# A change to a kernel

A Trainium2 kernel in raw Bass. Each change is traced through the code before it is run; then its result is given, and at the end why.

## The inputs

From the reference program:

~~~python
kernel_name = 'mk_vit_tower_d1_tok_img1024_r4_1ed54f'
~~~

The reference program's inputs, by name, type and shape:

~~~text
x: float32 [64, 3, 224, 224]
L0_tok_W: float32 [768, 256]
L0_attn_in_w: float32 [256, 256]
L0_attn_in_b: float32 [256]
L0_attn_mod_w1: float32 [256, 1024]
L0_attn_mod_b1: float32 [1024]
L0_attn_mod_w2: float32 [1024, 256]
L0_attn_mod_b2: float32 [256]
L0_attn_kernel: float32 [256, 64]
L0_attn_out_w: float32 [256, 256]
L0_attn_out_b: float32 [256]
L0_ffn_base_W: float32 [256, 256]
L0_ffn_base_b: float32 [256]
L0_ffn_shared_A: float32 [16, 256]
L0_ffn_shared_B: float32 [256, 16]
L0_ffn_routed_A: float32 [6, 16, 256]
L0_ffn_routed_B: float32 [6, 256, 16]
L0_ffn_router_W: float32 [6, 256]
L0_ffn_router_b: float32 [6]
~~~

## The kernel

This version passes the check below. Parts that the changes do not touch are left out, as marked.

~~~python
from collections import namedtuple
from contextlib import ExitStack
import numpy as np
import concourse.bass as bass
from concourse import mybir
F32 = mybir.dt.float32
F32R = mybir.dt.float32r
I32 = mybir.dt.int32
ACT = mybir.ActivationFunctionType
ALU = mybir.AluOpType
AX_X = mybir.AxisListType.X
P = 128
IMAGES, CHANNELS, SIDE, PATCH = 64, 3, 224, 16
GRID = SIDE // PATCH
N_TOK = GRID * GRID
FLAT = CHANNELS * PATCH * PATCH
DIM = 256
HID = 1024
TAPS = 64
EXPERTS, RANK = 6, 16
ROUTED = EXPERTS * RANK
ROUTE_COLS = ROUTED + EXPERTS
WIDE = DIM + ROUTE_COLS
LN_EPS = 1e-5
GATE_EPS = 1e-6
PAIR = 2
GROUPS = IMAGES // PAIR
GT = PAIR * N_TOK
KT = FLAT // P
DH = DIM // P
HC = HID // P
HALF = N_TOK // 2
NF = HALF + 1
NFP = NF + 1
BANK = 512
TILE = 128
TILES = 3
N_TILES = IMAGES * N_TOK // TILE
# ... lines 39 to 41 left out
Y_TILES = 5
Y_RING = Y_TILES * TILE
# ... lines 44 to 50 left out
GATE_STEPS = 25
RANGE_STEPS = 7
EXP_STEPS = 14
IN, UP, TURN_GATED, OUT, DOWN = (0, 1), (2, 3, 4, 5, 6, 8, 9, 10), 7, 11, (12, 13)
USES = 14
QUAD = 4
QUADS = (tuple(range(N_TILES - 2 * QUAD, N_TILES - QUAD)), tuple(range(N_TILES - QUAD, N_TILES)))
# ... lines 58 to 64 left out
    done = 0
    while done < n:
        at = (start + done) % ring
# ... lines 68 to 72 left out
def tower_program(nc: bass.Bass, x_first, x_second, x_rest, tok_w, in_w, w1, w2, taps_t, out_w, base_wt,
# ... lines 74 to 76 left out
    with ctx:
        def sb(name, shape, dt=F32):
            return ctx.enter_context(nc.sbuf_tensor(name, shape, dt))
        def sem(name):
            return ctx.enter_context(nc.semaphore(name))
# ... lines 82 to 87 left out
        outw_h, outw_l = pair("outw", [P, DH, DIM])
# ... lines 89 to 91 left out
        inverse = sb("inverse", [NF, 2, NFP])
        spec_k = sb("spec_k", [NF, 2, PAIR * DIM])
        ident = sb("ident", [P, P])
# ... lines 95 to 112 left out
        folded = sb("folded", [P, DH, 2, PAIR, NFP])
        fold_h, fold_l = pair("fold", [NF, 2, PAIR * DIM])
        prod = sb("prod", [P, 2, PAIR * DIM])
        spec_y = sb("spec_y", [P, 2, PAIR * DIM])
        y_h, y_l = pair("y", [P, DH, Y_RING])
# ... lines 118 to 124 left out
        gated = norm1[:, :, 0:ROUTED]
# ... lines 126 to 138 left out
        quad_rooms = [gate_room(
# ... lines 140 to 147 left out
        outw_f = flat_patches[:, bias_end:outw_end].rearrange("p (k n) -> p k n", k=DH)
        wide_f = flat_patches[:, outw_end:wide_f_end].rearrange("p (k n) -> p k n", k=DH)
        routedb_f = flat_patches[0:ROUTED + 1, wide_f_end:wide_f_end + DIM]
        quad_tokens = gelu[:, :, :].rearrange("p k t -> p (k t)")
        quad_x2 = [quad_tokens[:, q * DH * BANK:(q + 1) * DH * BANK].rearrange("p (k t) -> p k t", k=DH)
                   for q in range(2)]
        quad_gated = [quad_tokens[0:ROUTED + 1, (2 * DH + q) * BANK:(2 * DH + q + 1) * BANK] for q in range(2)]
# ... lines 155 to 160 stand in the diff
        turn = ctx.enter_context(nc.psum_tensor("turn", [P, 2, BANK], F32))
        rows_ps = ctx.enter_context(nc.psum_tensor("rows_ps", [P, 3, BANK], F32))
        rows_flat = rows_ps[:, :, :].rearrange("p b n -> p (b n)")
        def bank(i, use):
            return rotating[:, (USES * i + use) % 3]
        round_routes = rows_ps[:, :, DIM:WIDE]
        quad_out = ((rows_ps[:, 2], bank(GROUPS, OUT)), (rotating[:, 1], rotating[:, 2]))
# ... lines 168 to 176 stand in the diff
        second_in = sem("second_in")
        weight_in = {n: sem(n + "_in") for n in ("in_w", "w1", "w2", "dft", "route", "out_w", "routedb", "base")}
        ident_in = sem("ident_in")
# ... lines 180 to 187 left out
        quad_ones_row = sem("quad_ones_row")
        quad_weights = sem("quad_weights")
# ... lines 190 to 206 left out
        pe_idft = sem("pe_idft")
# ... lines 208 to 214 left out
        act_quad_norm = sem("act_quad_norm")
        act_quad_x2 = sem("act_quad_x2")
        act_quad_exp = sem("act_quad_exp")
        act_quad_gated = sem("act_quad_gated")
        dve_quad_h = sem("dve_quad_h")
        dve_quad_norm = sem("dve_quad_norm")
# ... lines 221 to 227 stand in the diff
        pe_quad_turned = sem("pe_quad_turned")
        pe_quad_ffn = sem("pe_quad_ffn")
        act_x1_hi = sem("act_x1_hi")
# ... lines 231 to 234 left out
        act_y_sin = sem("act_y_sin")
# ... lines 236 to 245 left out
        dve_spec = sem("dve_spec")
        dve_y = sem("dve_y")
# ... lines 248 to 250 left out
        dve_gate = sem("dve_gate")
        gate_done = sem("gate_done")
# ... lines 253 to 280 left out
        half = HID // 2
# ... lines 282 to 359 left out
        def _(pool):
# ... lines 361 to 384 left out
            def fold(g, m):
# ... lines 386 to 390 left out
                        pool.wait_ge(pad_zero, 1)
                fwd = modulated[:, m, :, 1:NF]
                back = modulated[:, m, :, N_TOK - 1:N_TOK - NF:-1]
# ... lines 394 to 399 stand in the diff
                pool.tensor_tensor(wide_f, wide_h[:, :, :].bitcast(F32), wide_l[:, :, :].bitcast(F32), ALU.add)\
                    .then_inc(quad_weights, 1)
                pool.tensor_tensor(routedb_f, routedb_h[:, :].bitcast(F32), routedb_l[:, :].bitcast(F32), ALU.add)\
                    .then_inc(quad_weights, 1)
            pool.memset(gated_h[ROUTED:ROUTED + 1, :].bitcast(F32), 1.0).then_inc(ones_row, 1)
            pool.memset(gated_l[ROUTED:ROUTED + 1, :].bitcast(F32), 0.0).then_inc(ones_row, 1)
# ... lines 406 to 432 left out
            pool.wait_ge(gate_done, last - 1)
            gelu_lo(last, 0)
            gelu_lo(last, 1)
            fold(last, 0)
# ... lines 437 to 442 stand in the diff
                act.wait_ge(weight_in[n], 32 if n == "dft" else 16 * len(splits[n]))
                if n == "base":
                    act.wait_ge(base_sum, DH)
                for src, waiting, hi, lo in splits[n]:
                    ins = act.activation(hi, waiting, ACT.Copy)
                ins.then_inc(weight_hi, 1)
            def patches_hi(r):
                act.wait_ge(patches_in, 16 * (r - 1))
                act.wait_ge(pe_embed, 2 * r)
                for k in range(KT):
                    act.activation(patches_h[:, k, :], patches[:, k, :], ACT.Copy).then_inc(act_patches_hi, 1)
            def normalise(r, e):
                act.wait_ge(dve_ln, LN_STEPS * (e + 1))
                which = 1 if r == 1 else 0
                for t in range(len(intake_tiles(r))):
                    if r == 0:
                        ps = rows_ps[:, t, 0:DIM]
                    elif r == 1:
                        ps = rotating[:, t, 0:DIM]
                    else:
                        ps = rows_flat[:, t * DIM:(t + 1) * DIM]
# ... lines 464 to 472 left out
            def project(g):
                for m in range(DH):
# ... lines 475 to 480 left out
                    act.activation(x_proj[:, m, :], bank(g + 1, IN[m])[:, 0:GT], ACT.Identity,
                                   bias=in_bias[:, m:m + 1]).then_inc(act_in, 1)
            def gelu_tile(g, k):
# ... lines 484 to 490 left out
                act.activation(gelu[:, k, :], bank(g + 1, UP[k])[:, 0:GT], ACT.Gelu,
                               bias=b1_bias[:, k:k + 1]).then_inc(act_gelu, 1)
            def gelu_hi(g, j):
                act.wait_ge(act_gelu, HC * g + 2 * j + 2)
                act.activation(gelu_h[:, 2 * j:2 * j + 2, :], gelu[:, 2 * j:2 * j + 2, :], ACT.Copy)\
                    .then_inc(act_gelu_hi, 1)
# ... lines 497 to 502 stand in the diff
                    act.activation(y_sin[:, m], inverted[:, m, :, 1, 0:NF], ACT.Copy).then_inc(act_y_sin, 1)
            def y_hi(g):
                for m in range(DH):
                    act.wait_ge(dve_y, DH * g + m + 1)
                    for off, at, n in ring_spans(g * GT, GT, Y_RING):
# ... lines 508 to 519 left out
            def last_y_hi():
                off, at, n = next(ring_spans((GROUPS - 1) * GT, GT, Y_RING))
                for m in range(DH):
                    act.wait_ge(dve_y, DH * (GROUPS - 1) + m + 1)
                    act.activation(y_h[:, m, at:at + n], y[:, m].rearrange("p i t -> p (i t)")[:, off:off + n],
                                   ACT.Copy).then_inc(act_y_hi, 1)
            def quad_normalise(q, ts):
                act.wait_ge(dve_ln, LN_STEPS * (GROUPS + q + 2))
                for t in ts:
                    ins = act.activation(quad_norm(t), h_sb[:, QUADS[q][t] % H_SLOTS, :], ACT.Identity,
# ... lines 530 to 539 stand in the diff
                act.activation(room.wide[:, 1].rearrange("p t e -> p (t e)"),
                               room.wide[:, 0].rearrange("p t e -> p (t e)"), ACT.Exp).then_inc(act_quad_exp, 1)
            def first_quad_gated_out():
                act.wait_ge(pe_quad_turned, 1)
                act.activation(quad_gated[0][0:ROUTED, :], rotating[0:ROUTED, 2, :], ACT.Copy)\
                    .then_inc(act_quad_gated, 1)
            def last_quad_gated_out():
                act.wait_ge(pe_quad_turned, 2)
                act.activation(quad_gated[1][0:ROUTED, 0:2 * TILE], quad_turned[1][0], ACT.Copy)\
                    .then_inc(act_quad_gated, 1)
# ... lines 550 to 622 left out
            gelu_hi(last, 2)
            gelu_tile(last, 6)
            gelu_tile(last, 7)
# ... lines 626 to 640 stand in the diff
        def _(dve):
            def first_rounds_lo():
                for n in range(KT // CHUNK):
                    ks = slice(n * CHUNK, (n + 1) * CHUNK)
                    dve.wait_ge(tok_w_hi, n + 1)
                    dve.tensor_tensor(tokw_l[:, ks, :], tokw_wait[n], tokw_h[:, ks, :].bitcast(F32),
                                      ALU.subtract).then_inc(tok_w_lo, 1)
# ... lines 648 to 686 left out
            def stats1(r):
                for t in range(len(intake_tiles(r))):
                    if r == 0:
                        dve.wait_ge(pe_embed, 2)
                        ps = rows_ps[:, t, 0:DIM]
                    elif r == 1:
                        dve.wait_ge(pe_embed, 4)
                        ps = rotating[:, t, 0:DIM]
                    else:
                        dve.wait_ge(pe_embed, 2 * r + (2 if t == 2 else 1))
                        ps = rows_flat[:, t * DIM:(t + 1) * DIM]
                    ins = dve.bn_stats(bn[:, 1 if r == 1 else 0, t, :], ps)
                return ins
            def stats2(d, which):
                dve.wait_ge(dve_h2, 2 * d + 2)
# ... lines 702 to 708 stand in the diff
                    done[0] += 1
                    ins.then_inc(dve_ln, 1)
                    if wait:
                        dve.wait_ge(dve_ln, LN_STEPS * e + done[0])
                link(stats)
                mean_m2 = mean_var[:, norms, 0:n]
                link(dve.tensor_reduce(mean_m2, bn[:, norms, 0:n].rearrange("p w t (x f) -> p w t f x", x=2)
                                       [:, :, :, 1:3, :], AX_X, ALU.add), wait=False)
                diff, within, between = tmp(12), tmp(13), tmp(14)
                link(dve.tensor_tensor(diff, bn[:, norms, 0:n, 1], bn[:, norms, 0:n, 4], ALU.subtract))
                link(dve.tensor_scalar(within, mean_m2[:, :, :, 1], 1.0 / DIM, LN_EPS, ALU.mult, ALU.add),
                     wait=False)
# ... lines 721 to 726 left out
                link(dve.tensor_tensor(tmp(4), guess, guess, ALU.mult))
                link(dve.scalar_tensor_tensor(out=tmp(5), in0=tmp(4), scalar=-RSQRT_K1, in1=v, op0=ALU.mult,
                                              op1=ALU.mult))
                link(dve.scalar_tensor_tensor(out=r1, in0=tmp(5), scalar=RSQRT_K1 * RSQRT_K2, in1=guess,
                                              op0=ALU.add, op1=ALU.mult))
# ... lines 732 to 739 stand in the diff
                                              op1=ALU.mult))
                link(dve.scalar_tensor_tensor(out=tmp(1), in0=mean_m2[:, :, :, 0], scalar=-0.5, in1=r,
                                              op0=ALU.mult, op1=ALU.mult))
                assert done[0] == LN_STEPS
# ... lines 744 to 755 left out
            def over_experts(a, n):
                return a.rearrange("p (t a) -> p t a", a=1).broadcast_to([P, n, EXPERTS])
            def gate_range(e, routes, room):
                n = room.n
                small = lambda c: room.small[:, c]
                wide = lambda c: room.wide[:, c].rearrange("p t e -> p (t e)")
# ... lines 762 to 796 left out
            def gate(before, routes, room):
                n = room.n
                small = lambda c: room.small[:, c]
                wide = lambda c: room.wide[:, c].rearrange("p t e -> p (t e)")
                done = [0]
                def link(ins):
                    done[0] += 1
                    ins.then_inc(dve_gate, 1)
                    dve.wait_ge(dve_gate, before + done[0])
                dve.wait_ge(dve_gate, before)
                link(dve.tensor_reduce(small(1), room.wide[:, 1], AX_X, ALU.add))
                link(dve.reciprocal(small(2), small(1)))
                gates = room.wide[:, 2]
                link(dve.tensor_tensor(gates, room.wide[:, 1], over_experts(small(2), n), ALU.mult))
                e4 = [P, n, EXPERTS, EXPERTS]
                other = gates.rearrange("p t (a e) -> p t a e", a=1).broadcast_to(e4)
                own = gates.rearrange("p t (e a) -> p t e a", a=1).broadcast_to(e4)
                link(dve.tensor_tensor(room.cmp[:, 0], other, own, ALU.subtract))
                flat = lambda c: room.cmp[:, c].rearrange("p t e f -> p (t e f)")
                link(dve.tensor_tensor(flat(1), flat(0), room.thr, ALU.is_gt))
                link(dve.tensor_reduce(room.wide[:, 3], room.cmp[:, 1], AX_X, ALU.add))
                link(dve.scalar_tensor_tensor(out=wide(4), in0=wide(3), scalar=1.5, in1=wide(2), op0=ALU.is_lt,
                                              op1=ALU.mult))
                link(dve.tensor_reduce(small(3), room.wide[:, 4], AX_X, ALU.add))
                link(dve.tensor_scalar(small(4), small(3), GATE_EPS, None, ALU.add))
                link(dve.reciprocal(small(5), small(4)))
                link(dve.tensor_tensor(room.wide[:, 5], room.wide[:, 4], over_experts(small(5), n),
                                       ALU.mult))
                assert done[0] == GATE_STEPS - EXP_STEPS
                hidden = routes[:, 0:n, 0:ROUTED].rearrange("p t (e r) -> p t e r", r=RANK)
                weight = room.wide[:, 5].rearrange("p t (e a) -> p t e a", a=1)\
                    .broadcast_to([P, n, EXPERTS, RANK])
                dve.tensor_tensor(room.gated.rearrange("p t (e r) -> p t e r", r=RANK), hidden, weight,
                                  ALU.mult).then_inc(gate_done, 1)
# ... lines 831 to 835 left out
            def modulate(g, m):
                dve.wait_ge(pe_w2, DH * g + m + 1)
                dve.wait_ge(act_in, DH * g + m + 1)
                if g > 0:
                    dve.wait_ge(pool_fold, DH * (g - 1) + m + 1)
                elif m == 0:
                    dve.wait_ge(const_in, 16 * CONST_LOADS)
                    dve.wait_ge(weight_lo, len(ORDER) - 1)
                dve.scalar_tensor_tensor(out=modulated[:, m, :, :].rearrange("p a t -> p (a t)"),
                                         in0=bank(g + 1, DOWN[m])[:, 0:GT], scalar=b2_bias[:, m:m + 1],
                                         in1=x_proj[:, m, :], op0=ALU.add, op1=ALU.mult).then_inc(dve_mod, 1)
# ... lines 847 to 859 left out
            def spectrum_of_y(g):
                dve.wait_ge(dve_spec, 3 * g + 1)
                dve.tensor_tensor(spec_y[0:NF, 0, :], spec_y[0:NF, 0, :], prod[0:NF, 0, :], ALU.subtract)\
                    .then_inc(dve_spec, 1)
                dve.tensor_tensor(spec_y[0:NF, 1, :], spec_y[0:NF, 1, :], prod[0:NF, 1, :], ALU.add)\
                    .then_inc(dve_spec, 1)
            def whole_y(g):
                for m in range(DH):
                    dve.wait_ge(act_y_sin, DH * g + m + 1)
                    dve.tensor_tensor(y[:, m, :, 0:NF], inverted[:, m, :, 0, 0:NF], y_sin[:, m], ALU.add)
                    dve.tensor_tensor(y[:, m, :, NF:N_TOK], inverted[:, m, :, 0, HALF - 1:0:-1],
                                      y_sin[:, m, :, HALF - 1:0:-1], ALU.subtract).then_inc(dve_y, 1)
# ... lines 872 to 894 left out
            def gated_lo(d, ps):
                n = len(output_tiles(d)) * TILE
                dve.wait_ge(act_gated_hi, d + 1)
                dve.tensor_tensor(gated_l[0:ROUTED, 0:n], ps[0:ROUTED, 0:n], gated_h[0:ROUTED, 0:n].bitcast(F32),
                                  ALU.subtract).then_inc(dve_gated_lo, 1)
            def last_fold():
                dve.wait_ge(dve_mod, DH * (GROUPS - 1) + 2)
                fwd = modulated[:, 1, :, 1:NF]
                back = modulated[:, 1, :, N_TOK - 1:N_TOK - NF:-1]
                dve.tensor_tensor(folded[:, 1, 0, :, 1:NF], fwd, back, ALU.add)
                dve.tensor_copy(folded[:, 1, 0, :, 0:1], modulated[:, 1, :, 0:1])
                dve.tensor_tensor(folded[:, 1, 1, :, 1:NF], fwd, back, ALU.subtract).then_inc(dve_last_fold, 1)
            def last_fold_lo():
                for x in range(2):
# ... lines 909 to 921 stand in the diff
                    dve.wait_ge(act_y_hi, DH * (GROUPS - 1) + m + 1)
                    dve.tensor_tensor(y_l[:, m, at:at + n], y[:, m].rearrange("p i t -> p (i t)")[:, off:off + n],
                                      y_h[:, m, at:at + n].bitcast(F32), ALU.subtract).then_inc(dve_y_lo, 1)
            def pair_slots(q, n):
                slot = QUADS[q][2 * n] % H_SLOTS
                return h_sb[:, slot:slot + 2, :]
            def quad_mixer(q, n, count):
                dve.wait_ge(pe_quad_out, 2 * q + count + 1)
                hs = pair_slots(q, n)
                dve.tensor_tensor(hs, quad_out[q][n].rearrange("p (t d) -> p t d", t=2), hs, ALU.add)\
                    .then_inc(dve_quad_h, 1)
            def quad_stats(q, n, count):
                dve.wait_ge(dve_quad_h, 2 * q + count + 1)
                for t in range(2):
                    ins = dve.bn_stats(bn[:, n, t, :], h_sb[:, QUADS[q][2 * n + t] % H_SLOTS, :])
                return ins
            def quad_normalise(q, ts):
                if q > 0:
                    dve.wait_ge(pe_quad_turn, DH * q)
                dve.wait_ge(dve_ln, LN_STEPS * (GROUPS + q + 2))
                for t in ts:
                    ins = dve.tensor_scalar(quad_norm(t), h_sb[:, QUADS[q][t] % H_SLOTS, :],
# ... lines 944 to 976 stand in the diff
                dve.wait_ge(pe_ffn, d + 1)
                hs = h_sb[:, slot, :]
                dve.tensor_tensor(hs, rows[:, 0, 0:DIM], hs, ALU.add).then_inc(dve_first_row, 1)
                hs = h_sb[:, slot + 1:slot + n, :]
                dve.tensor_tensor(hs, rows[:, 1:n, 0:DIM], hs, ALU.add).then_inc(dve_result, 1)
            first_rounds_lo()
            keep_h(0)
            stats = stats1(0)
            layer_norm_scales(0, stats, slice(0, 1), 3)
            keep_h(1)
            stats = stats1(1)
# ... lines 988 to 1038 left out
            gelu_lo(last, 3)
            finish(last - 2, rows_ps)
            whole_y(last - 1)
            y_lo(last - 1)
# ... lines 1043 to 1071 stand in the diff
                pe.matmul(ps, w_h, x_h, start=first, stop=False, skip_group_check=onto_read)
                pe.matmul(ps, w_h, x_l, start=False, stop=False, skip_group_check=onto_read)
                return pe.matmul(ps, w_l, x_h, start=False, stop=last, skip_group_check=onto_read)
            def embed_block(ps, high, low, t, k):
                toks = slice(t * TILE, (t + 1) * TILE)
# ... lines 1077 to 1143 left out
            def mlp_down(g, m, cs):
                if g == 0 and m == 0:
                    pe.wait_ge(w2_lo, 1)
                for c in cs:
                    if m == 0 and c in (0, 2):
                        pe.wait_ge(gelu_lo_early, 2 * g + c // 2 + 1)
                    elif m == 0 and c in (4, 6):
                        pe.wait_ge(gelu_lo_late, 2 * g + c // 2 - 1)
                    ins = mm3(bank(g + 1, DOWN[m])[:, 0:GT], w2_h[:, c, m * P:(m + 1) * P],
                              w2_l[:, c, m * P:(m + 1) * P], gelu_h[:, c, :], gelu_l[:, c, :],
                              c == 0, c == HC - 1)
                if cs[-1] == HC - 1:
                    ins.then_inc(pe_w2, 1)
            def base_route(d, rows, hi, lo):
                pe.wait_ge(dve_x2_lo, DH * d + DH)
                for t in range(len(output_tiles(d))):
                    toks = slice(t * TILE, (t + 1) * TILE)
# ... lines 1161 to 1164 left out
            def turn_gated(d, ps):
                pe.wait_ge(gate_done, d + 1)
# ... lines 1167 to 1169 left out
            def routed(d, rows):
                pe.wait_ge(dve_gated_lo, d + 1)
                if d == 0:
                    pe.wait_ge(ones_row, 2)
                for t in range(len(output_tiles(d))):
                    toks = slice(t * TILE, (t + 1) * TILE)
# ... lines 1176 to 1187 stand in the diff
                for t, tile in enumerate(QUADS[0]):
                    ins = mixer_out(tile, quad_place(quad_out[0], t))
# ... lines 1190 to 1219 stand in the diff
                    for c in range(DH):
# ... lines 1221 to 1243 stand in the diff
                        pe.wait_ge(pool_fold, DH * (GROUPS - 1) + 1)
                    else:
                        pe.wait_ge(dve_last_fold, 1)
# ... lines 1247 to 1256 left out
            def keep_clock(ps, n):
                for _ in range(n):
                    pe.matmul(ps[:, 0:BANK], w1_h[:, 0, 0:P], w1_h[:, 0, 0:BANK], start=True, stop=True)
# ... lines 1260 to 1273 left out
            def inverse_dft(g):
                pe.wait_ge(dve_spec, 3 * g + 3)
                for m in range(DH):
                    for img in range(PAIR):
                        c = img * DIM + m * P
                        for x in range(2):
# ... lines 1280 to 1285 stand in the diff
                    ins = mm3(ps, y_h[:, c, toks], y_l[:, c, toks], outw_h[:, c, :], outw_l[:, c, :],
                              c == 0, c == DH - 1)
                return ins
            def mixer_tiles(d, two, one):
                tiles = output_tiles(d)
                mixer_out(tiles[0], two[:, 0:DIM])
                mixer_out(tiles[1], two[:, DIM:2 * DIM]).then_inc(pe_out, 1)
                if len(tiles) == 3:
                    mixer_out(tiles[2], one).then_inc(pe_out, 1)
# ... lines 1295 to 1377 left out
            pe.wait_ge(act_gelu, HC * last + 3)
            turn_gated(last - 2, bank(GROUPS, TURN_GATED))
            pe.wait_ge(act_gelu, HC * last + 4)
            mlp_up(last, 5)
            pe.wait_ge(act_gelu, HC * last + 5)
            mlp_up(last, 6)
            routed(last - 2, rows_ps)
            mlp_up(last, 7)
            pe.wait_ge(act_gelu, HC * last + 7)
            mlp_down(last, 0, (0, 1))
# ... lines 1388 to 1425 stand in the diff
    cos, sin = np.cos(angle), np.sin(angle)
    sin[[0, HALF], :] = 0.0
    sin[:, [0, HALF]] = 0.0
    weight = np.where((f == 0) | (f == HALF), 1.0, 2.0) / N_TOK
    fwd = cos[:, :NF].copy()
    fwd[HALF] *= 0.5
    earlier = np.tril(np.ones((EXPERTS, EXPERTS)), -1) * -TINY
# ... lines 1433 to 1486 left out
~~~

## The check

Each version is built for the chip and then run in the instruction-level simulator with its race detector on. The run must end, and the outputs must be finite and agree with the reference within bounds. A version can fail by a data race, a semaphore race, a deadlock, NaN or inf, wrong values, a read of memory that it has not written, or a refusal by the build. The simulator fills memory that was never written with NaN and refuses most reads of bytes that still belong to an earlier tile.

## Change 1, to the kernel above

~~~diff
--- before.py
+++ after.py
@@ -155,6 +155,8 @@
         quad_ones = quad_tokens[ROUTED:ROUTED + 1, 2 * DH * BANK:(2 * DH + 2) * BANK]
         def quad_norm(t):
             return norm2[:, t, :] if t < TILES else x_proj[:, 0, 0:DIM]
+        def channels(spectrum, x, m):
+            return spectrum[0:NF, x, :].rearrange("p (i c) -> p i c", i=PAIR)[:, :, m * P:(m + 1) * P]
         y_sin = prod[:, :, :].rearrange("p a n -> p (a n)")[:, 0:DH * PAIR * NF]\
             .rearrange("p (m i t) -> p m i t", m=DH, i=PAIR)
         rotating = ctx.enter_context(nc.psum_tensor("rotating", [P, 3, BANK], F32))
@@ -168,9 +170,13 @@
         quad_turn = (rows_ps[:, 0:2], turn[:, :, :])
         quad_routes = [ps[:, 0:QUAD * ROUTE_COLS].rearrange("p (t c) -> p t c", t=QUAD)
                        for ps in (rows_ps[:, 2], rotating[:, 1])]
+        last_inverted = [ps.rearrange("p (i x t) -> p i x t", i=PAIR, x=2) for ps in (rows_ps[:, 1, :], turn[:, 1, :])]
+        last_y_sin = folded[:, :, :, :, :].rearrange("p m x i t -> p (m x i t)")[:, 0:DH * PAIR * NF]\
+            .rearrange("p (m i t) -> p m i t", m=DH, i=PAIR)
+        last_turn = [turn[:, n, :].rearrange("p (m t) -> p m t", m=DH) for n in range(2)]
         quad_base = ((rotating[:, 0], rows_ps[:, 0]), (turn[:, 0], turn[:, 1]))
         quad_turned = ((rotating[0:ROUTED, 2, 0:BANK // 2], rotating[0:ROUTED, 2, BANK // 2:BANK]),
-                       (rows_ps[0:ROUTED, 1, 0:BANK // 2], rotating[0:ROUTED, 1, 0:BANK // 2]))
+                       (rows_ps[0:ROUTED, 1, 0:BANK // 2], rotating[0:ROUTED, 2, 0:BANK // 2]))
         inverted = turn[:, :, :].rearrange("p m (i x t) -> p m i x t", i=PAIR, x=2)
         tok_w_in = [sem(f"tok_w_in{n}") for n in range(KT // CHUNK)]
         first_in = [sem(f"first_in{n}") for n in range(KT // CHUNK)]
@@ -221,7 +227,11 @@
         dve_quad_gated = sem("dve_quad_gated")
         dve_quad_result = sem("dve_quad_result")
         dve_last_fold = sem("dve_last_fold")
-        QUAD_GATE = GATE_STEPS - EXP_STEPS + 3
+        dve_half_spec = sem("dve_half_spec")
+        pool_half_spec = sem("pool_half_spec")
+        dve_quad_x2 = sem("dve_quad_x2")
+        dve_tile_gated = sem("dve_tile_gated")
+        QUAD_GATE = 11
         pe_quad_out = sem("pe_quad_out")
         pe_quad_turn = sem("pe_quad_turn")
         pe_quad_routes = sem("pe_quad_routes")
@@ -394,6 +404,12 @@
                 pool.tensor_tensor(folded[:, m, 0, :, 1:NF], fwd, back, ALU.add)
                 pool.tensor_copy(folded[:, m, 0, :, 0:1], modulated[:, m, :, 0:1])
                 pool.tensor_tensor(folded[:, m, 1, :, 1:NF], fwd, back, ALU.subtract).then_inc(pool_fold, 1)
+            def half_spectrum():
+                pool.wait_ge(quad_ones_row, 1)
+                pool.wait_ge(dve_half_spec, 1)
+                for x, op in ((0, ALU.subtract), (1, ALU.add)):
+                    pool.tensor_tensor(channels(spec_y, x, 0), channels(spec_y, x, 0), channels(prod, x, 0), op)\
+                        .then_inc(pool_half_spec, 1)
             def whole_weights():
                 pool.tensor_tensor(outw_f, outw_h[:, :, :].bitcast(F32), outw_l[:, :, :].bitcast(F32), ALU.add)\
                     .then_inc(quad_weights, 1)
@@ -437,6 +453,7 @@
             pool.wait_ge(gelu_lo_late, 2 * GROUPS)
             pool.wait_ge(pool_fold, DH * last + 1)
             pool.memset(quad_ones, 1.0).then_inc(quad_ones_row, 1)
+            half_spectrum()
         @block.scalar
         def _(act):
             def split_hi(n):
@@ -497,6 +514,8 @@
             def fold_hi(g):
                 act.wait_ge(pe_turn_fold, g + 1)
                 act.activation(fold_h[:, :, :], turn[0:NF, :, :], ACT.Copy).then_inc(act_fold_hi, 1)
+            def y_sine_half(m):
+                act.activation(last_y_sin[:, m], last_inverted[m][:, :, 1, 0:NF], ACT.Copy).then_inc(act_y_sin, 1)
             def y_sine(g):
                 for m in range(DH):
                     act.wait_ge(pe_idft, DH * g + m + 1)
@@ -530,10 +549,13 @@
                                          bias=ln_tmp[:, 1, t // 2, t % 2:t % 2 + 1],
                                          scale=ln_tmp[:, 0, t // 2, t % 2:t % 2 + 1])
                 ins.then_inc(act_quad_norm, 1)
-            def quad_tokens_out(q):
+            def first_quad_tokens_out():
                 for m in range(DH):
-                    act.wait_ge(pe_quad_turn, DH * q + m + 1)
-                    act.activation(quad_x2[q][:, m, :], quad_turn[q][:, m, :], ACT.Copy).then_inc(act_quad_x2, 1)
+                    act.wait_ge(pe_quad_turn, m + 1)
+                    act.activation(quad_x2[0][:, m, :], quad_turn[0][:, m, :], ACT.Copy).then_inc(act_quad_x2, 1)
+            def last_quad_tokens_out():
+                act.wait_ge(pe_quad_turn, DH + 2)
+                act.activation(quad_x2[1][:, :, 2 * TILE:], last_turn[1], ACT.Copy).then_inc(act_quad_x2, 1)
             def quad_exp(q):
                 room = quad_rooms[q]
                 act.wait_ge(dve_gate, GATE_STEPS * (GROUPS - 2) + QUAD_GATE * q + 3)
@@ -626,15 +648,18 @@
             gelu_hi(last, 3)
             y_sine(last - 1)
             y_hi(last - 1)
+            quad_normalise(0, (2, 3))
             last_fold_hi()
-            quad_normalise(0, (2, 3))
-            quad_tokens_out(0)
+            first_quad_tokens_out()
+            act.wait_ge(pe_idft, DH * last + 1)
+            y_sine_half(0)
             quad_exp(0)
-            y_sine(last)
+            act.wait_ge(pe_idft, DH * last + 2)
+            y_sine_half(1)
             last_y_hi()
             first_quad_gated_out()
-            quad_normalise(1, (3,))
-            quad_tokens_out(1)
+            quad_normalise(1, (2, 3))
+            last_quad_tokens_out()
             quad_exp(1)
             last_quad_gated_out()
         @block.vector
@@ -702,7 +727,7 @@
                 for t, j in enumerate(output_tiles(d)):
                     ins = dve.bn_stats(bn[:, which, t, :], h_sb[:, j % H_SLOTS, :])
                 return ins
-            def layer_norm_scales(e, stats, norms, n, meanwhile=None):
+            def layer_norm_scales(e, stats, norms, n):
                 done = [0]
                 tmp = lambda c: ln_tmp[:, c, norms, 0:n]
                 def link(ins, wait=True):
@@ -732,8 +757,6 @@
                 link(dve.tensor_scalar(tmp(7), r1, 0.375, None, ALU.mult), wait=False)
                 link(dve.tensor_tensor(tmp(8), r1, r1, ALU.mult))
                 link(dve.tensor_tensor(tmp(9), tmp(8), v, ALU.mult))
-                if meanwhile:
-                    meanwhile()
                 link(dve.scalar_tensor_tensor(out=tmp(10), in0=tmp(9), scalar=-10.0 / 3.0, in1=tmp(9),
                                               op0=ALU.add, op1=ALU.mult))
                 link(dve.scalar_tensor_tensor(out=r, in0=tmp(10), scalar=5.0, in1=tmp(7), op0=ALU.add,
@@ -909,13 +932,26 @@
                     dve.wait_ge(act_fold_hi, GROUPS + x)
                     dve.tensor_tensor(fold_l[:, x, :], turn[0:NF, x, :], fold_h[:, x, :].bitcast(F32),
                                       ALU.subtract).then_inc(dve_fold_lo, 1)
-            def last_products():
+            def half_products(m):
+                y_re, y_im, p_re, p_im = (channels(a, x, m) for a in (spec_y, prod) for x in range(2))
+                k_re, k_im = (channels(spec_k, x, m) for x in range(2))
+                x_re, x_im = (channels(turn, x, m) for x in range(2))
                 dve.wait_ge(pe_dft, GROUPS)
-                dve.tensor_tensor(spec_y[0:NF, 0, :], turn[0:NF, 0, :], spec_k[:, 0, :], ALU.mult)
-                dve.tensor_tensor(prod[0:NF, 1, :], turn[0:NF, 0, :], spec_k[:, 1, :], ALU.mult)
+                dve.tensor_tensor(y_re, x_re, k_re, ALU.mult)
+                dve.tensor_tensor(p_im, x_re, k_im, ALU.mult)
                 dve.wait_ge(pe_dft, GROUPS + 1)
-                dve.tensor_tensor(prod[0:NF, 0, :], turn[0:NF, 1, :], spec_k[:, 1, :], ALU.mult)
-                dve.tensor_tensor(spec_y[0:NF, 1, :], turn[0:NF, 1, :], spec_k[:, 0, :], ALU.mult).then_inc(dve_spec, 1)
+                dve.tensor_tensor(p_re, x_im, k_im, ALU.mult)
+                dve.tensor_tensor(y_im, x_im, k_re, ALU.mult).then_inc(dve_half_spec, 1)
+                if m == 1:
+                    dve.wait_ge(dve_half_spec, 2)
+                    dve.tensor_tensor(y_re, y_re, p_re, ALU.subtract)
+                    dve.tensor_tensor(y_im, y_im, p_im, ALU.add).then_inc(dve_half_spec, 1)
+            def whole_y_half(m):
+                dve.wait_ge(act_y_sin, DH * (GROUPS - 1) + m + 1)
+                cosine = last_inverted[m][:, :, 0]
+                dve.tensor_tensor(y[:, m, :, 0:NF], cosine[:, :, 0:NF], last_y_sin[:, m], ALU.add)
+                dve.tensor_tensor(y[:, m, :, NF:N_TOK], cosine[:, :, HALF - 1:0:-1],
+                                  last_y_sin[:, m, :, HALF - 1:0:-1], ALU.subtract).then_inc(dve_y, 1)
             def last_y_lo():
                 off, at, n = next(ring_spans((GROUPS - 1) * GT, GT, Y_RING))
                 for m in range(DH):
@@ -944,33 +980,65 @@
                                             ln_tmp[:, 0, t // 2, t % 2:t % 2 + 1],
                                             ln_tmp[:, 1, t // 2, t % 2:t % 2 + 1], ALU.mult, ALU.add)
                 ins.then_inc(dve_quad_norm, 1)
+            def last_quad_tokens_out():
+                dve.wait_ge(pe_quad_turn, DH + 1)
+                dve.tensor_copy(quad_x2[1][:, :, 0:2 * TILE], last_turn[0]).then_inc(dve_quad_x2, 1)
+            def quad_link(q, n, ins, wait=True):
+                ins.then_inc(dve_gate, 1)
+                if wait:
+                    dve.wait_ge(dve_gate, GATE_STEPS * (GROUPS - 2) + QUAD_GATE * q + n)
             def quad_logits(q):
                 room, n = quad_rooms[q], QUAD
-                done = GATE_STEPS * (GROUPS - 2) + QUAD_GATE * q
                 if q == 0:
                     dve.wait_ge(quad_consts, 32)
                 dve.wait_ge(pe_quad_routes, q + 1)
                 logits = room.wide[:, 11]
-                dve.tensor_tensor(logits, quad_routes[q][:, :, ROUTED:ROUTE_COLS],
-                                  room.bias.rearrange("p (t e) -> p t e", t=n), ALU.add).then_inc(dve_gate, 1)
-                dve.wait_ge(dve_gate, done + 1)
-                dve.tensor_reduce(room.small[:, 0], logits, AX_X, ALU.max).then_inc(dve_gate, 1)
-                dve.wait_ge(dve_gate, done + 2)
-                dve.tensor_tensor(room.wide[:, 0], logits, over_experts(room.small[:, 0], n), ALU.subtract)\
-                    .then_inc(dve_gate, 1)
-            def quad_gate(q):
+                quad_link(q, 1, dve.tensor_tensor(logits, quad_routes[q][:, :, ROUTED:ROUTE_COLS],
+                                                  room.bias.rearrange("p (t e) -> p t e", t=n), ALU.add))
+                quad_link(q, 2, dve.tensor_reduce(room.small[:, 0], logits, AX_X, ALU.max))
+                quad_link(q, 3, dve.tensor_tensor(room.wide[:, 0], logits, over_experts(room.small[:, 0], n),
+                                                  ALU.subtract), wait=False)
+            def quad_ranks(q):
+                room, n = quad_rooms[q], QUAD
+                e4 = [P, n, EXPERTS, EXPERTS]
+                logits = room.wide[:, 0]
+                dve.wait_ge(dve_gate, GATE_STEPS * (GROUPS - 2) + QUAD_GATE * q + 3)
+                other = logits.rearrange("p t (a e) -> p t a e", a=1).broadcast_to(e4)
+                own = logits.rearrange("p t (e a) -> p t e a", a=1).broadcast_to(e4)
+                quad_link(q, 4, dve.tensor_tensor(room.cmp[:, 0], other, own, ALU.subtract))
+                flat = lambda c: room.cmp[:, c].rearrange("p t e f -> p (t e f)")
+                quad_link(q, 5, dve.tensor_tensor(flat(1), flat(0), room.thr, ALU.is_gt))
+                quad_link(q, 6, dve.tensor_reduce(room.wide[:, 3], room.cmp[:, 1], AX_X, ALU.add))
+            def quad_weights_of(q):
+                room = quad_rooms[q]
+                small = lambda c: room.small[:, c]
+                wide = lambda c: room.wide[:, c].rearrange("p t e -> p (t e)")
                 dve.wait_ge(act_quad_exp, q + 1)
-                gate(GATE_STEPS * (GROUPS - 2) + QUAD_GATE * q + 3, quad_routes[q], quad_rooms[q])
-            def quad_gated_out():
-                dve.wait_ge(pe_quad_turned, 2)
+                dve.wait_ge(dve_gate, GATE_STEPS * (GROUPS - 2) + QUAD_GATE * q + 6)
+                quad_link(q, 7, dve.scalar_tensor_tensor(out=wide(4), in0=wide(3), scalar=1.5, in1=wide(1),
+                                                         op0=ALU.is_lt, op1=ALU.mult), wait=False)
+                quad_link(q, 8, dve.tensor_reduce(small(1), room.wide[:, 1], AX_X, ALU.add))
+                quad_link(q, 9, dve.tensor_reduce(small(3), room.wide[:, 4], AX_X, ALU.add))
+                quad_link(q, 10, dve.scalar_tensor_tensor(out=small(4), in0=small(1), scalar=GATE_EPS, in1=small(3),
+                                                          op0=ALU.mult, op1=ALU.add))
+                quad_link(q, 11, dve.reciprocal(small(5), small(4)))
+            def quad_gated_rows(q):
+                room = quad_rooms[q]
+                for t in range(QUAD):
+                    hidden = quad_routes[q][:, t, 0:ROUTED].rearrange("p (e r) -> p e r", r=RANK)
+                    chosen = room.wide[:, 4, t, :].rearrange("p (e a) -> p e a", a=1).broadcast_to([P, EXPERTS, RANK])
+                    dve.scalar_tensor_tensor(out=room.gated[:, t, :].rearrange("p (e r) -> p e r", r=RANK),
+                                             in0=hidden, scalar=room.small[:, 5, t:t + 1], in1=chosen, op0=ALU.mult,
+                                             op1=ALU.mult).then_inc(dve_tile_gated, 1)
+            def last_quad_gated_out():
+                dve.wait_ge(pe_quad_turned, 3)
                 dve.tensor_copy(quad_gated[1][0:ROUTED, 2 * TILE:], quad_turned[1][1])\
                     .then_inc(dve_quad_gated, 1)
-            def quad_finish(q):
-                for n in range(2):
-                    dve.wait_ge(pe_quad_ffn, 2 * q + n + 1)
-                    hs = pair_slots(q, n)
-                    dve.tensor_tensor(hs, quad_base[q][n].rearrange("p (t d) -> p t d", t=2), hs, ALU.add)\
-                        .then_inc(dve_quad_result, 1)
+            def quad_finish(q, n):
+                dve.wait_ge(pe_quad_ffn, 2 * q + n + 1)
+                hs = pair_slots(q, n)
+                dve.tensor_tensor(hs, quad_base[q][n].rearrange("p (t d) -> p t d", t=2), hs, ALU.add)\
+                    .then_inc(dve_quad_result, 1)
             def finish(d, rows):
                 tiles = output_tiles(d)
                 slot, n = tiles[0] % H_SLOTS, len(tiles)
@@ -1043,29 +1111,39 @@
             dve.wait_ge(dve_y_lo, DH * last)
             modulate(last, 0)
             quad_mixer(0, 0, 0)
+            quad_stats(0, 0, 0)
             quad_mixer(0, 1, 1)
-            quad_stats(0, 0, 0)
             stats = quad_stats(0, 1, 1)
-            layer_norm_scales(GROUPS + 1, stats, slice(0, 2), 2, meanwhile=lambda: (modulate(last, 1), last_fold()))
+            layer_norm_scales(GROUPS + 1, stats, slice(0, 2), 2)
+            modulate(last, 1)
+            last_fold()
             quad_normalise(0, (0, 1))
             last_fold_lo()
-            last_products()
-            spectrum_of_y(last)
+            half_products(0)
+            half_products(1)
             quad_logits(0)
-            whole_y(last)
+            whole_y_half(0)
+            quad_ranks(0)
+            whole_y_half(1)
             last_y_lo()
-            quad_gate(0)
+            quad_weights_of(0)
             quad_mixer(1, 1, 0)
             quad_stats(1, 1, 0)
+            quad_gated_rows(0)
             quad_mixer(1, 0, 1)
             stats = quad_stats(1, 0, 1)
             layer_norm_scales(GROUPS + 2, stats, slice(0, 2), 2)
-            quad_normalise(1, (0, 1, 2))
-            quad_finish(0)
+            quad_normalise(1, (0, 1))
+            last_quad_tokens_out()
+            quad_finish(0, 0)
+            quad_finish(0, 1)
             quad_logits(1)
-            quad_gate(1)
-            quad_gated_out()
-            quad_finish(1)
+            quad_ranks(1)
+            quad_weights_of(1)
+            quad_gated_rows(1)
+            last_quad_gated_out()
+            quad_finish(1, 0)
+            quad_finish(1, 1)
         @block.tensor
         def _(pe):
             def mm3(ps, w_h, w_l, x_h, x_l, first, last, onto_read=False):
@@ -1176,12 +1254,6 @@
                     ins = mm3(rows[:, t, 0:DIM], gated_h[:, toks], gated_l[:, toks], routedb_h[:, :],
                               routedb_l[:, :], False, True, onto_read=True)
                 ins.then_inc(pe_ffn, 1)
-            def whole_out(tile, ps):
-                at = tile * TILE - (GROUPS - 1) * GT
-                flat_y = y.rearrange("p m i t -> p m (i t)")
-                for c in range(DH):
-                    ins = pe.matmul(ps, flat_y[:, c, at:at + TILE], outw_f[:, c, :], start=c == 0, stop=c == DH - 1)
-                return ins
             def quad_place(banks, t):
                 return banks[t // 2][:, t % 2 * DIM:(t % 2 + 1) * DIM]
             def first_quad_out():
@@ -1190,30 +1262,62 @@
                     if t % 2 == 1:
                         ins.then_inc(pe_quad_out, 1)
             def last_quad_out():
+                flat_y = y.rearrange("p m i t -> p m (i t)")
+                def half(t, c):
+                    at = QUADS[1][t] * TILE - (GROUPS - 1) * GT
+                    return pe.matmul(quad_place(quad_out[1], t), flat_y[:, c, at:at + TILE], outw_f[:, c, :],
+                                     start=c == 0 and t in (1, 2), stop=c == DH - 1, skip_group_check=True)
                 pe.wait_ge(quad_weights, 1)
+                pe.wait_ge(dve_y, DH * GROUPS - 1)
+                for t in (2, 3, 1):
+                    half(t, 0)
                 pe.wait_ge(dve_y, DH * GROUPS)
-                for t in (2, 3, 1):
-                    ins = whole_out(QUADS[1][t], quad_place(quad_out[1], t))
-                    if t == 3:
-                        ins.then_inc(pe_quad_out, 1)
+                half(2, 1)
+                half(3, 1).then_inc(pe_quad_out, 1)
+                half(1, 1)
                 pe.wait_ge(dve_y_lo, DH * GROUPS)
-                mixer_out(QUADS[1][0], quad_place(quad_out[1], 0)).then_inc(pe_quad_out, 1)
-            def quad_turn_x2(q):
-                pe.wait_ge(act_quad_norm, q + 1)
-                pe.wait_ge(dve_quad_norm, q + 1)
+                toks = slice((QUADS[1][0] % Y_TILES) * TILE, (QUADS[1][0] % Y_TILES) * TILE + TILE)
+                for c in range(DH):
+                    ins = mm3(quad_place(quad_out[1], 0), y_h[:, c, toks], y_l[:, c, toks], outw_h[:, c, :],
+                              outw_l[:, c, :], False, c == DH - 1, onto_read=True)
+                ins.then_inc(pe_quad_out, 1)
+            def first_quad_turn_x2():
+                pe.wait_ge(act_quad_norm, 1)
+                pe.wait_ge(dve_quad_norm, 1)
                 for m in range(DH):
                     for t in range(QUAD):
-                        ins = pe.transpose(quad_turn[q][:, m, t * TILE:(t + 1) * TILE],
+                        ins = pe.transpose(quad_turn[0][:, m, t * TILE:(t + 1) * TILE],
                                            quad_norm(t)[:, m * P:(m + 1) * P], ident[:, :])
                     ins.then_inc(pe_quad_turn, 1)
-            def quad_routes_products(q):
+            def last_quad_turn_x2():
+                for n in range(2):
+                    if n == 0:
+                        pe.wait_ge(dve_quad_norm, 2)
+                    else:
+                        pe.wait_ge(act_quad_norm, 2)
+                    for t in range(2):
+                        for m in range(DH):
+                            ins = pe.transpose(last_turn[n][:, m, t * TILE:(t + 1) * TILE],
+                                               quad_norm(2 * n + t)[:, m * P:(m + 1) * P], ident[:, :])
+                    ins.then_inc(pe_quad_turn, 1)
+            def quad_route(q, t, c, clear):
+                return pe.matmul(quad_routes[q][:, t, :], quad_x2[q][:, c, t * TILE:(t + 1) * TILE],
+                                 wide_f[:, c, DIM:WIDE], start=clear, stop=c == DH - 1, skip_group_check=True)
+            def first_quad_routes():
                 pe.wait_ge(quad_weights, 2)
                 for c in range(DH):
-                    pe.wait_ge(act_quad_x2, DH * q + c + 1)
+                    pe.wait_ge(act_quad_x2, c + 1)
                     for t in range(QUAD):
-                        ins = pe.matmul(quad_routes[q][:, t, :], quad_x2[q][:, c, t * TILE:(t + 1) * TILE],
-                                        wide_f[:, c, DIM:WIDE], start=c == 0 and t == 0, stop=c == DH - 1,
-                                        skip_group_check=True)
+                        ins = quad_route(0, t, c, c == 0 and t == 0)
+                ins.then_inc(pe_quad_routes, 1)
+            def last_quad_routes():
+                for t in range(QUAD):
+                    if t == 0:
+                        pe.wait_ge(dve_quad_x2, 1)
+                    elif t == 2:
+                        pe.wait_ge(act_quad_x2, DH + 1)
+                    for c in range(DH):
+                        ins = quad_route(1, t, c, t == 0 and c == 0)
                 ins.then_inc(pe_quad_routes, 1)
             def quad_base_products(q, ts):
                 for t in ts:
@@ -1221,23 +1325,13 @@
                         pe.matmul(quad_place(quad_base[q], t), quad_x2[q][:, c, t * TILE:(t + 1) * TILE],
                                   wide_f[:, c, 0:DIM], start=c == 0 and t % 2 == 0, stop=c == DH - 1,
                                   skip_group_check=t % 2 == 1)
-            def quad_turn_gated(q):
-                pe.wait_ge(gate_done, GROUPS - 1 + q)
-                for t in range(QUAD):
-                    ins = pe.transpose(quad_turned[q][t // 2][:, t % 2 * TILE:(t % 2 + 1) * TILE],
-                                       quad_rooms[q].gated[:, t, :], ident[:, :])
-                ins.then_inc(pe_quad_turned, 1)
-            def quad_routed(q):
-                pe.wait_ge(quad_weights, 3)
-                pe.wait_ge(quad_ones_row, 1)
-                pe.wait_ge(act_quad_gated, q + 1)
-                for t in range(QUAD):
-                    if q == 1 and t == 2:
-                        pe.wait_ge(dve_quad_gated, 1)
-                    ins = pe.matmul(quad_place(quad_base[q], t), quad_gated[q][:, t * TILE:(t + 1) * TILE],
-                                    routedb_f, start=False, stop=True, skip_group_check=True)
-                    if t % 2 == 1:
-                        ins.then_inc(pe_quad_ffn, 1)
+            def quad_turn_gated(q, t):
+                pe.wait_ge(dve_tile_gated, QUAD * q + t + 1)
+                return pe.transpose(quad_turned[q][t // 2][:, t % 2 * TILE:(t % 2 + 1) * TILE],
+                                    quad_rooms[q].gated[:, t, :], ident[:, :])
+            def quad_routed(q, t):
+                return pe.matmul(quad_place(quad_base[q], t), quad_gated[q][:, t * TILE:(t + 1) * TILE],
+                                 routedb_f, start=False, stop=True, skip_group_check=True)
             def last_turn_fold():
                 for m in range(DH):
                     if m == 0:
@@ -1280,6 +1374,13 @@
                             ins = pe.matmul(inverted[:, m, img, x, 0:NFP], spec_y[0:NF, x, c:c + P],
                                             inverse[:, x, :], start=True, stop=True)
                     ins.then_inc(pe_idft, 1)
+            def last_inverse_dft(m):
+                for img in range(PAIR):
+                    c = img * DIM + m * P
+                    for x in range(2):
+                        ins = pe.matmul(last_inverted[m][:, img, x, 0:NFP], spec_y[0:NF, x, c:c + P], inverse[:, x, :],
+                                        start=True, stop=True)
+                ins.then_inc(pe_idft, 1)
             def mixer_out(tile, ps):
                 toks = slice((tile % Y_TILES) * TILE, (tile % Y_TILES) * TILE + TILE)
                 for c in range(DH):
@@ -1388,38 +1489,53 @@
             inverse_dft(last - 1)
             mlp_down(last, 0, range(2, HC))
             pe.wait_ge(act_gelu, HC * last + 8)
-            mlp_down(last, 1, (0, 1))
             pe.wait_ge(dve_result, last - 1)
             pe.wait_ge(dve_y_lo, DH * last)
             first_quad_out()
-            mlp_down(last, 1, range(2, HC))
+            mlp_down(last, 1, range(HC))
             pe.wait_ge(dve_y, DH * last)
             free = rotating[:, 1]
             pe.wait_ge(dve_mod, DH * last + 1)
             keep_clock(free, 2)
             last_turn_fold()
-            keep_clock(free, 5)
+            first_quad_turn_x2()
+            keep_clock(free, 1)
             last_dft()
-            quad_turn_x2(0)
-            keep_clock(free, 1)
-            quad_routes_products(0)
-            keep_clock(free, 1)
-            inverse_dft(last)
+            first_quad_routes()
             quad_base_products(0, (0,))
+            pe.wait_ge(pool_half_spec, 2)
+            last_inverse_dft(0)
+            pe.wait_ge(dve_half_spec, 3)
+            last_inverse_dft(1)
             pe.wait_ge(dve_mod, DH * last + 2)
             last_quad_out()
             quad_base_products(0, (1, 2))
             pe.wait_ge(dve_quad_h, 3)
-            quad_turn_gated(0)
+            for t in range(QUAD):
+                ins = quad_turn_gated(0, t)
+            ins.then_inc(pe_quad_turned, 1)
             quad_base_products(0, (3,))
-            quad_routed(0)
-            keep_clock(rows_ps[:, 1], 2)
-            quad_turn_x2(1)
-            quad_routes_products(1)
+            pe.wait_ge(quad_weights, 3)
+            pe.wait_ge(quad_ones_row, 1)
+            pe.wait_ge(act_quad_gated, 1)
+            for t in range(QUAD):
+                ins = quad_routed(0, t)
+                if t % 2 == 1:
+                    ins.then_inc(pe_quad_ffn, 1)
+            last_quad_turn_x2()
+            last_quad_routes()
             quad_base_products(1, range(QUAD))
-            keep_clock(rows_ps[:, 1], 2)
-            quad_turn_gated(1)
-            quad_routed(1)
+            pe.wait_ge(dve_quad_h, 4)
+            quad_turn_gated(1, 0)
+            quad_turn_gated(1, 1).then_inc(pe_quad_turned, 1)
+            quad_turn_gated(1, 2)
+            quad_turn_gated(1, 3).then_inc(pe_quad_turned, 1)
+            pe.wait_ge(act_quad_gated, 2)
+            quad_routed(1, 0)
+            quad_routed(1, 1).then_inc(pe_quad_ffn, 1)
+            pe.wait_ge(dve_quad_gated, 1)
+            quad_routed(1, 2)
+            quad_routed(1, 3).then_inc(pe_quad_ffn, 1)
 def shape_constants():
     f, t = np.arange(NF), np.arange(N_TOK)
     angle = 2 * np.pi * ((f[:, None] * t[None, :]) % N_TOK) / N_TOK
~~~

### Trace

1. Hunks in order.
 - View `channels` is added.
 - `last_inverted` (rows_ps bank 1, turn bank 1), `last_y_sin` (in `folded`) and `last_turn` (turn 0, 1) are added; `quad_turned[1][1]` moves from rotating 1 to rotating 2.
 - Four semaphores are added; `QUAD_GATE` goes from 14 to 11.
 - Pool gains `half_spectrum`.
 - ACT gains `y_sine_half`, split token copies and a new order.
 - DVE loses `meanwhile`; it gains half products, half y, ranks on logits, unnormalised weights and per-tile gated rows.
 - PE gets split inverse transforms, half-contracted `last_quad_out`, a per-pair last turn and new waits.

2. Bank map. `bank(32, use)` is `(448+use)%3`: OUT=11 gives 0, DOWN gives 1 and 2. So `quad_out` is (rows 2, rot 0), (rot 1, rot 2); `quad_base` is (rot 0, rows 0), (turn 0, turn 1); routes are rows 2 and rot 1; first turn is rows 0, 1.

3. Is rot 2 free when `mlp_down(last, 1, range(HC))` starts? Its last writer is UP[7]=10, 458%3=2, and `pe.wait_ge(act_gelu, HC * last + 8)` precedes. Rot 0 for `first_quad_out` held UP 5 (456%3=0), covered by the same wait. rows_ps is covered by `dve_result, last - 1`. All three are free.

4. Does moving ACT's `quad_normalise(0, (2, 3))` before `last_fold_hi` overwrite `x_proj[:, 0]` early? It waits `dve_ln` for LN_STEPS*34, issued after `modulate(last, 0)` and both mixers, which waited on `first_quad_out`. `modulate(last, 1)` reads `x_proj[:, 1]`, other bytes. PE had finished the earlier norm2 transposes. The move is ordered.

5. Cycle check for the first quad. PE: `last_turn_fold` needs `dve_last_fold`, issued by DVE after layer norm and `modulate(last, 1)`, which needs only pe_w2. `first_quad_turn_x2` needs `dve_quad_norm` 1, issued before `last_fold_lo`, and ACT's norm, now ahead of `last_fold_hi`. The waits inside `last_dft` are left out; its producers stand earlier on their queues. `first_quad_routes` needs act_quad_x2 = 1, 2, which ACT issues before its new `pe_idft` wait. No cycle there.

6. `half_products`. The generator yields spec_y 0, spec_y 1, prod 0, prod 1, so y_re = x_re·k_re − x_im·k_im and y_im = x_im·k_re + x_re·k_im. The signs match the old code. Each multiply has one PSUM input. Channels m=0 are columns 0:128 and 256:384; m=1 are 128:256 and 384:512. Pool waits `dve_half_spec, 1` and works on SBUF only, in disjoint columns from DVE's m=1. DVE waits 2 before its own add, so its read-after-write is gated; the count ends at 3. PE reads m=0 after `pool_half_spec, 2` and m=1 after `dve_half_spec, 3`. The old `y_sin` alias in prod was last read by DVE's `whole_y(last - 1)`, which DVE's own `dve.wait_ge(dve_y_lo, DH * last)` covers.

7. Does `last_inverse_dft(0)` collide in rows 1? Its last reader is ACT's token copy m=1, and routes waited act_quad_x2 = 2. `last_inverse_dft(1)` in turn 1: `dve_half_spec, 3` means both halves read turn. Offsets are 128 per (i, x) and NFP = 100 fits. Each matmul is a complete group, and the Trainium skill's PSUM page says `first_mm` clears bits and not data, so four starts in one bank are harmless.

8. `last_y_sin` takes 2·2·99 = 396 of `folded`'s 800 columns. Could a fold transpose still be reading? ACT waits pe_idft 63, which PE issues after `last_turn_fold`; m=1 lies in other columns. DVE reads after act_y_sin 63 and 64, so it meets written data and does not share the bank with ACT.

9. `last_quad_out`, order t=2, 3, 1 with c=0. Start at t=2 clears rot 2; t=3 has no start and overwrites columns 256:512 with clear bits. Start at t=1 clears rot 1. The c=1 products add. Tile 0's first product, start False, meets clear bits in 0:256 and overwrites, then adds. No other start touches rot 1 between. dve_y 63 covers `y[:, 0]`, 64 the rest; offsets are 8, 136, 264, the last ending at 392. Rot 2 was released by `dve_mod, DH * last + 2`, rot 1 by the 63 wait. pe_quad_out goes 3 at tile 3, 4 at tile 0, matching the mixers' 2q+count+1 and their banks rot 2, then rot 1.

10. Gate arithmetic. The base is 25·30 = 750. Links 1 to 3 are logits, max, difference; ACT waits +3. Ranks wait +3 and give 4 to 6; weights wait +6 and give 7 to 11. Link 7 is unwaited, but link 8 waits 8 before link 9 reads wide 4. Next quad starts at 761 = 750+11. Values: e/(sum chosen + GATE_EPS·S) equals the old (e/S)/(sum chosen/S + GATE_EPS). Ranking by logits keeps softmax order, and the threshold still breaks equal ones. `room`'s storage is left out; it must only differ from the live buffers, and that cannot be read here.

11. Gated rows: `scalar=room.small[:, 5, t:t + 1]` is [P, 1], in1 is SBUF, in0 is the only PSUM stream tensor. DVE reads rows 2 while PE writes rot 2 after `dve_quad_h, 3`, or rows 0: different banks. dve_tile_gated runs 1..4, then 5..8, against `QUAD * q + t + 1`. pe_quad_turned is 1 after q=0, then 2 and 3; ACT waits 1 and 2, DVE waits 3.

12. Last turn. Turn 0 was released by half_spec 3; turn 1's readers finished by dve_y 64. pe_quad_turn is 2, then 3 (DVE copies tiles 0, 1) and 4 (ACT copies tiles 2, 3). Norm rewrites wait on the first transposes: DVE by `pe_quad_turn, DH * q`, ACT by its own token waits. Routes into rot 1 wait dve_quad_x2, later on DVE than the reading mixer. Tiles 2, 3 wait act_quad_x2 3, and so bases into turn follow both copies.

13. `quad_turned[1]`: rows 1 was last read before dve_y 64; rot 2 was last read by ACT before act_quad_gated 1. DVE meanwhile reads rot 1, so the relocation avoids a shared bank. Routed pairs release pe_quad_ffn 3 and 4; DVE reads turn 0 while PE writes turn 1. quad_gated row 96 comes from `quad_ones`, waited.

14. Second-half cycle check. DVE's `last_quad_tokens_out` needs PE past `quad_routed` of quad 0, which needs ACT's gated copy, which needs tile_gated 4, issued earlier on DVE. ACT's exp 1 needs +3 of quad 1, which DVE gives before waiting on it. The chain ends.

15. Weighing: no counter, bank or start flag disagrees. The riskiest access is tile 0's unstarted product in rot 1, closed by `start=c == 0 and t in (1, 2)`. Unseen room storage is the remaining doubt. The forecast is a pass.

Verdict before the run: it passes the check (chance of passing: 86 in 100).

### Result

The version passed the check. It also gave the right result on a Trainium2 chip.

## Why change 1 passed

A near version failed with a data race:

~~~text
PsumBankConflict: PSUM bank conflict (core 0): PE WRITE(turn) and the earlier DVE READ(turn) both use PSUM bank 3, partitions 0-31, and nothing orders them: the earlier instruction is DVE instruction #2492 and engine PE is only synchronized with DVE instructions through #2490.
Prior Instruction I-7752 : DVE TensorTensor out=[dt.float32@prod_set+640:[[1024, 99], [256, 2], [1, 128]]] in=[dt.float32@turn_set+128:[[1024, 99], [256, 2], [1, 128]], dt.float32@spec_k_set+640:[[1024, 99], [256, 2], [1, 128]]] op=AluOpType.mult 
[cut]
~~~

From that version to this one:

~~~diff
--- before.py
+++ after.py
@@ -171,4 +171,7 @@
         quad_routes = [ps[:, 0:QUAD * ROUTE_COLS].rearrange("p (t c) -> p t c", t=QUAD)
                        for ps in (rows_ps[:, 2], rotating[:, 1])]
+        last_inverted = [ps.rearrange("p (i x t) -> p i x t", i=PAIR, x=2) for ps in (rows_ps[:, 1, :], turn[:, 1, :])]
+        last_y_sin = folded[:, :, :, :, :].rearrange("p m x i t -> p (m x i t)")[:, 0:DH * PAIR * NF]\
+            .rearrange("p (m i t) -> p m i t", m=DH, i=PAIR)
         last_turn = [turn[:, n, :].rearrange("p (m t) -> p m t", m=DH) for n in range(2)]
         quad_base = ((rotating[:, 0], rows_ps[:, 0]), (turn[:, 0], turn[:, 1]))
@@ -513,5 +516,5 @@
                 act.activation(fold_h[:, :, :], turn[0:NF, :, :], ACT.Copy).then_inc(act_fold_hi, 1)
             def y_sine_half(m):
-                act.activation(y_sin[:, m], inverted[:, m, :, 1, 0:NF], ACT.Copy).then_inc(act_y_sin, 1)
+                act.activation(last_y_sin[:, m], last_inverted[m][:, :, 1, 0:NF], ACT.Copy).then_inc(act_y_sin, 1)
             def y_sine(g):
                 for m in range(DH):
@@ -946,7 +949,8 @@
             def whole_y_half(m):
                 dve.wait_ge(act_y_sin, DH * (GROUPS - 1) + m + 1)
-                dve.tensor_tensor(y[:, m, :, 0:NF], inverted[:, m, :, 0, 0:NF], y_sin[:, m], ALU.add)
-                dve.tensor_tensor(y[:, m, :, NF:N_TOK], inverted[:, m, :, 0, HALF - 1:0:-1],
-                                  y_sin[:, m, :, HALF - 1:0:-1], ALU.subtract).then_inc(dve_y, 1)
+                cosine = last_inverted[m][:, :, 0]
+                dve.tensor_tensor(y[:, m, :, 0:NF], cosine[:, :, 0:NF], last_y_sin[:, m], ALU.add)
+                dve.tensor_tensor(y[:, m, :, NF:N_TOK], cosine[:, :, HALF - 1:0:-1],
+                                  last_y_sin[:, m, :, HALF - 1:0:-1], ALU.subtract).then_inc(dve_y, 1)
             def last_y_lo():
                 off, at, n = next(ring_spans((GROUPS - 1) * GT, GT, Y_RING))
@@ -1375,5 +1379,5 @@
                     c = img * DIM + m * P
                     for x in range(2):
-                        ins = pe.matmul(inverted[:, m, img, x, 0:NFP], spec_y[0:NF, x, c:c + P], inverse[:, x, :],
+                        ins = pe.matmul(last_inverted[m][:, img, x, 0:NFP], spec_y[0:NF, x, c:c + P], inverse[:, x, :],
                                         start=True, stop=True)
                 ins.then_inc(pe_idft, 1)
~~~

The easiest place to break is the first inverse transform. PE issues `last_inverse_dft(0)` after `pe.wait_ge(pool_half_spec, 2)`. That follows only `dve_half_spec` 1, the end of `half_products(0)`, so DVE may still be inside `half_products(1)`, reading `turn`.

What keeps it right is `last_inverted`. The m=0 result goes to `rows_ps[:, 1, :]`, whose last reader, ACT's token copy, was waited for at `act_quad_x2` 2. The m=1 result goes to `turn[:, 1, :]`, after `pe.wait_ge(dve_half_spec, 3)`, when every product has read `turn`.

The near version wrote `inverted[:, 0]`, which is `turn` bank 0. The message names PE's write and a DVE multiply from `turn_set+128` into `prod_set+640`: the `p_im` product of `half_products(1)`. PE was synchronised through #2490, and this is #2492.

The rule is in the message and on the Trainium skill's PSUM page: two engines may not touch one bank and quadrant unordered, whatever the columns.

The near version's `y_sin` also lay over `prod`. Its m=0 part, columns 0 to 197, meets `p_re` of m=1 at 128 to 197, so it was likely a second race (not run). `last_y_sin` in `folded` removes it.

The trace in hindsight. Step 7 decided it, with step 8: `rows_ps` bank 1 is released by `act_quad_x2` 2, `turn` bank 1 by `dve_half_spec` 3, and `folded` by `pe_idft` 63. Step 7 does not spell out that DVE still reads `turn` during the m=0 transform, and step 15 ranks tile 0's unstarted product as riskier.

Step 5 is false at "which needs only pe_w2": `modulate(last, 1)` also waits `act_in` at 64 and `pool_fold` at 62. Those waits make no cycle.

Step 5 on `last_dft`'s waits and step 10 on `room`'s storage rested on left-out lines. The pass settles both for the simulator, and the chip run gave the right result too.

To carry over. When a stage is split so that its first half's consumer starts early, check that the consumer's output PSUM bank and scratch are not still read or written by the second half, since disjoint columns of one bank and quadrant do not separate two engines.
